# A change to a kernel

A Trainium2 kernel in raw Bass. Each change is traced through the code before it is run; then its result is given, and at the end why.

## The inputs

The reference program's inputs, by name, type and shape:

~~~text
x: float32 [1250, 768]
src: int32 [41250]
dst: int32 [41250]
L0_gnn_Wsrc: float32 [2, 768, 768]
L0_gnn_bsrc: float32 [2, 768]
L0_gnn_Wdst: float32 [2, 768, 768]
L0_gnn_bdst: float32 [2, 768]
L0_gnn_attn: float32 [2, 8, 96]
L0_gnn_ln_w: float32 [2, 768]
L0_gnn_ln_b: float32 [2, 768]
L0_gnn_on_w: float32 [768]
L0_gnn_on_b: float32 [768]
L0_mix_W_qkv: float32 [768, 2304]
L0_mix_b_qkv: float32 [2304]
L0_mix_W_out: float32 [768, 768]
L0_mix_b_out: float32 [768]
L0_ffn_in_weight: float32 [384, 768]
L0_ffn_in_bias: float32 [384]
L0_ffn_out_weight: float32 [384, 768]
~~~

## The kernel

This version passes the check below. Parts that the changes do not touch are left out, as marked.

~~~python
from contextlib import ExitStack, contextmanager
import concourse.bass as bass
from concourse import mybir
F32, BF16, I32 = mybir.dt.float32, mybir.dt.bfloat16, mybir.dt.int32
ALU, ACT, AX = mybir.AluOpType, mybir.ActivationFunctionType, mybir.AxisListType
P = 128
N, D, E = 1250, 768, 41250
LAYERS, H = 2, 8
HD = D // H
NT = -(-N // P)
FULL = N // P
LAST = N - FULL * P
KC = D // P
HALF = D // 2
HK = P // H
HW = HD + 1
# ... lines 17 to 19 left out
HM = 4
HH = H // HM
G = 4
ME = G * P
TILE_BITS = 7
UNROLL = 4
S = 32
QS = P // S
QS_BITS = 2
NS = NT * QS
TILES = (E + NS * (P - 1)) // P
NM = -(-TILES // G)
COLS = -(-NM * G // P)
# ... lines 33 to 42 left out
MIX_D = 64
# ... lines 44 to 46 left out
EP, ER = 125, E // 125
# ... lines 48 to 50 left out
    def __init__(self, engine, sem, at=0):
        self.engine, self.sem, self.at = engine, sem, at
    def __call__(self, instruction):
        self.at = self.at + 1
# ... lines 55 to 57 left out
    def sb(name, shape, dtype=F32):
        return ctx.enter_context(nc.sbuf_tensor(name, shape, dtype))
# ... lines 60 to 75 left out
class Norm:
    SIGNALS = ["stats_done", "order", "applied"]
    def __init__(self, sb, name, sems, count=NT):
# ... lines 79 to 97 left out
    def scales(self, step):
# ... lines 99 to 103 left out
        step(dve.tensor_tensor(self.dev[:], means, self.mean[:].unsqueeze(2).broadcast_to([P, n, 4]), ALU.subtract))
# ... lines 105 to 115 left out
    def apply(self, dve, data, gain, offset):
        if gain is None:
            with dve.Fori(0, NT) as t:
                dve.tensor_scalar(rows_of(data, t), rows_of(data, t), self.mean[:, bass.ds(t, 1)], self.rstd[:, bass.ds(t, 1)],
                                  ALU.subtract, ALU.mult).then_inc(self.applied, 1)
            dve.wait_ge(self.applied, NT)
        else:
            with dve.Fori(0, NT) as t:
                dve.scalar_tensor_tensor(rows_of(data, t), rows_of(data, t), self.mean[:, bass.ds(t, 1)], gain[:],
                                         ALU.subtract, ALU.mult).then_inc(self.applied, 1)
# ... lines 126 to 130 left out
def load_and_norm(x, nc, nodes, ident, iota_p, node_of, iota_row, row_valid, head_mask, head_rows, quarter_mask, **_):
    with ExitStack() as ctx:
# ... lines 133 to 136 left out
        with nc.Block() as block:
# ... lines 138 to 143 left out
            def _(pool):
                pool.memset(ident[:], 0.0).then_inc(made, 1)
                pool.memset(row_valid[:], 1.0).then_inc(made, 1)
                pool.wait_ge(made, 2)
                pool.affine_select(out=ident[:], in_=ident[:], compare_op=ALU.not_equal, fill=1.0, base=0,
# ... lines 149 to 161 left out
            def _(dve):
                dve.memset(nodes[:, FULL, :], 0.0).then_inc(pad_zero, 1)
                dve.wait_ge(made, 4)
                dve.tensor_reduce(head_mask[:], by_head(ident[:]), AX.XY, ALU.add).then_inc(pad_zero, 1)
                quarters = ident[:].rearrange("p (j a m) -> p j a m", j=QS, m=HM)[:, :, 0:HH, :]
# ... lines 167 to 170 left out
                dve.tensor_copy(head_rows[:].rearrange("p (m d) -> p m d", m=HM), head_of[:].unsqueeze(2).broadcast_to([P, HM, S])).then_inc(pad_zero, 1)
# ... lines 172 to 174 left out
def pad_and_check(src, dst, nc, src_pad, dst_pad, unsorted, **_):
    with ExitStack() as ctx:
        sb = allocator(nc, ctx)
        zeros = sb("pc_zeros", [1, ME], I32)
        here_i, next_i = sb("pc_here_i", [EP, ER], I32), sb("pc_next_i", [EP, ER], I32)
        here, after, falls = sb("pc_here", [EP, ER]), sb("pc_after", [EP, ER]), sb("pc_falls", [EP, ER])
# ... lines 181 to 184 left out
        with nc.Block() as block:
# ... lines 186 to 205 left out
            def _(dve):
# ... lines 207 to 210 left out
                step(dve.tensor_copy(after[:], next_i[:]))
                step(dve.tensor_tensor(falls[:], here[:], after[:], ALU.is_gt))
# ... lines 213 to 321 left out
        at = j * NM
# ... lines 323 to 327 left out
def index_edges(dst, nc, ident, iota_p, node_of, iota_row, src_index, dst_local, first_dst, still_first, block_of, sum_of,
                src_pad, dst_pad, local_rows, global_rows, run_flags, block_list, **_):
    with ExitStack() as ctx:
        sb = allocator(nc, ctx)
        before = sb("ix_before", [1, 1])
        dst_i, dst_f, junk = sb("ix_dst_i", [EP, ER], I32), sb("ix_dst_f", [EP, ER]), sb("ix_junk", [EP, ER])
        count, ones = sb("ix_count", [EP, NS]), sb("ix_ones", [EP, P])
        start = sb("ix_start", [P, NS + 1])
        first = sb("ix_first", [P, NS + 1])
        size, size_i, none = sb("ix_size", [P, NS]), sb("ix_size_i", [P, NS], I32), sb("ix_none", [P, NS])
        tile_no, step_to = sb("ix_tile_no", [P, COLS]), sb("ix_step", [P, NS - 1])
        passed, part = sb("ix_passed", [P, COLS, NS - 1]), sb("ix_part", [P, COLS, NS - 1])
        quarter = sb("ix_quarter", [P, COLS], I32)
        blk, blk_i, shift = sb("ix_blk", [P, COLS]), sb("ix_blk_i", [P, COLS], I32), sb("ix_shift", [P, COLS])
# ... lines 342 to 349 left out
        spare = sb("ix_spare", [1, G])
# ... lines 351 to 357 left out
        with nc.Block() as block:
            @block.sync
            def _(sp):
# ... lines 361 to 370 left out
                sp.dma_start(block_of[:].rearrange("o (m j) -> o m j", j=G), block_list[0:G * NM].rearrange("(o j m) -> o m j", o=1, j=G),
# ... lines 372 to 387 left out
            def _(pe):
                pe.wait_ge(counted, 1)
                pe.matmul(ps[:, 0, 0:NS], ones[:], count[:], start=True, stop=True).then_inc(summed, 1)
                pe.wait_ge(cols_ready, 2)
                for c in range(COLS):
                    for k, what in enumerate((rows[:, c, 0, :], local[:, c, :])):
                        pe.transpose(ps[:, 1 + k, c * P:(c + 1) * P], what, ident[:]).then_inc(summed, 1)
# ... lines 395 to 400 left out
            def _(dve):
# ... lines 402 to 406 left out
                dve.memset(first[:, 0:1], 0.0).then_inc(order, 1)
# ... lines 408 to 411 left out
                for b in range(NS):
# ... lines 413 to 416 left out
                step(dve.tensor_copy(start[:, 1:], ps[:, 0, 0:NS]))
                step(dve.tensor_tensor(size[:], start[:, 1:], start[:, 0:NS], ALU.subtract))
# ... lines 419 to 422 left out
                step(dve.tensor_tensor_scan(first[:, 1:], none[:], size[:], 0.0, ALU.add, ALU.add))
                step(dve.tensor_tensor(passed[:], over(first[:, 1:NS], COLS), tile_no[:].unsqueeze(2).broadcast_to([P, COLS, NS - 1]), ALU.is_le))
# ... lines 425 to 431 left out
                step(dve.tensor_tensor(step_to[:], first[:, 1:NS], first[:, 0:NS - 1], ALU.subtract))
                step(dve.tensor_scalar(step_to[:], step_to[:], float(-P), None, ALU.mult))
                step(dve.tensor_tensor(step_to[:], step_to[:], start[:, 1:NS], ALU.add))
                step(dve.tensor_tensor(step_to[:], step_to[:], start[:, 0:NS - 1], ALU.subtract))
                step(dve.tensor_tensor(part[:], passed[:], over(step_to[:], COLS), ALU.mult))
                step(dve.tensor_reduce(base[:], part[:], AX.X, ALU.add))
                step(dve.tensor_scalar(shift[:], tile_no[:], float(P), None, ALU.mult))
                step(dve.tensor_tensor(base[:], base[:], shift[:], ALU.add))
# ... lines 440 to 442 left out
                step(dve.tensor_tensor(step_to[:], start[:, 2:], start[:, 1:NS], ALU.subtract))
# ... lines 444 to 446 left out
                step(dve.tensor_tensor(valid[:], end[:], base[:], ALU.subtract))
                step(dve.tensor_scalar(shift[:], blk[:], float(-S), 1.0, ALU.mult, ALU.add))
# ... lines 449 to 455 left out
                step(dve.tensor_tensor(local[:], rows[:, :, 1, :], shift[:].unsqueeze(2).broadcast_to([P, COLS, P]), ALU.add))
# ... lines 457 to 469 left out
                step(dve.tensor_copy(row[:].rearrange("p m j -> p (m j)"), block_of[:]))
# ... lines 471 to 474 left out
                step(dve.tensor_scalar(spare[:], iota_row[0:1, 0:G], float(NS - 1), None, ALU.add))
                step(dve.tensor_tensor(diff[:], spare[:].unsqueeze(1).broadcast_to([1, NM, G]), row[:], ALU.subtract))
# ... lines 477 to 479 left out
                step(dve.tensor_copy(sum_of[:], row[:].rearrange("p m j -> p (m j)")))
# ... lines 481 to 489 left out
def persistent(nc, sb):
    def dram(name, shape, dtype=F32):
        return nc.dram_tensor(name, shape, dtype).ap()
    return dict(
        nc=nc,
        ident=sb("ident", [P, P]),
# ... lines 496 to 500 left out
        head_rows=sb("head_rows", [P, P]),
        quarter_mask=sb("quarter_mask", [P, 2, G * HH]),
        row_valid=sb("row_valid", [P, NT]),
        src_index=sb("src_index", [P, NM + UNROLL, G], I32),
        dst_local=sb("dst_local", [P, NM, G], BF16),
        block_of=sb("block_of", [1, NM * G], I32),
        sum_of=sb("sum_of", [1, NM * G], I32),
# ... lines 508 to 523 left out
def project(layer, Wsrc, bsrc, Wdst, bdst, attn, dst_rows, sems, nc, ident, nodes, table, **_):
    with ExitStack() as ctx:
        sb = allocator(nc, ctx)
        weights = [sb(f"pr_w{s}", [P, KC, D]) for s in range(2)]
# ... lines 528 to 535 left out
        turned = ctx.enter_context(nc.psum_tensor("pr_turned", [P, 2 * BANK], F32))
# ... lines 537 to 547 left out
        with nc.Block() as block:
            @block.sync
            def _(sp):
# ... lines 551 to 553 left out
                for s, (w, loaded) in enumerate(((Wsrc, src_w_loaded), (Wdst, dst_w_loaded))):
                    sp.dma_start(weights[s][:], w.rearrange("l k n -> (l k) n")[bass.ds(layer * D, D), :]
# ... lines 556 to 598 left out
            def _(pe):
                def turn(t, b):
                    pe.wait_ge(node_ready, t + 1)
                    pe.wait_ge(node_t_ready, t + 1)
                    for c in range(KC):
                        last = pe.transpose(turned[:, c * P:(c + 1) * P], node[b][:, c * P:(c + 1) * P], ident[:])
# ... lines 605 to 613 left out
                def tile(t, b, more=True):
                    pe.wait_ge(node_t_ready, t + 2)
                    product(t, b, weights[0], src_w_loaded, src_ps, src_taken, src_done)
                    if more:
                        turn(t + 1, 1 - b)
                    product(t, b, weights[1], dst_w_loaded, dst_ps, dst_taken, dst_done)
# ... lines 620 to 623 left out
                turn(0, 0)
# ... lines 625 to 628 left out
                tile(NT - 1, 1, more=False)
            @block.vector
            def _(dve):
# ... lines 632 to 640 left out
                with dve.Fori(0, NT // 2) as i:
                    for b in range(2):
# ... lines 643 to 645 left out
                        for row, ps, offset, taken, done in ((src_row[b], src_ps, bias[0], src_taken, src_done),
                                                             (dst_row, dst_ps, bias[1], dst_taken, dst_done)):
                            dve.wait_ge(done, t + 1)
                            for half in range(2):
                                heads = slice(half * H // 2, (half + 1) * H // 2)
                                step(dve.tensor_tensor(by_head(row[:, 0:D])[:, heads], ps[:, half, 0:HALF].rearrange("p (h g r) -> p h g r", h=H // 2, r=QUAD),
# ... lines 652 to 658 left out
                                dve.sem_inc(row_ready, 1)
                        for s in range(SPLIT - 1):
                            dve.wait_ge(split_done, 3 * t + s + 1)
                            step(dve.tensor_tensor(dst_row[:], dst_row[:], parts[b][:, s, :], ALU.subtract))
                            dve.sem_inc(split_ready, 1)
                        dve.wait_ge(split_done, 3 * t + 3)
BANKS = 4
SCANS = 4
ADDS = 2 * G
EXPS = 1 + G
TAIL = 3
LOOPS = (NM - TAIL) // UNROLL
assert LOOPS * UNROLL + TAIL == NM
def landed(layer, b, rounds):
    return 16 * G * (layer * len(range(b, NM, UNROLL)) + rounds)
def places_of(nc, engine, places, m, macros, count=NS):
    return nc.values_load_multi_w_load_instructions(places[0:1, bass.ds(m * G, macros * G)], engines=(engine,), min_val=0, max_val=count - 1,
                                                    skip_runtime_bounds_check_because="a count of the blocks before the last one, or a spare one")[1]
def macro(i, k):
    return i * UNROLL + k, k % UNROLL, i + k // UNROLL
def attend(layer, sums, table, attn, local_rows, global_rows, run_flags, src_index, dst_local, first_dst, still_first, block_of, sum_of,
           iota_row, node_of, ident, head_mask, head_rows, quarter_mask, dst_rows, sems, nc, **_):
    with ExitStack() as ctx:
        sb = allocator(nc, ctx)
        rows = [sb(f"at_rows{b}", [P, G, TX]) for b in range(UNROLL)]
        index = [sb(f"at_index{b}", [P, G], I32) for b in range(UNROLL)]
        place = [sb(f"at_place{b}", [SP_ROWS, ME], BF16) for b in range(UNROLL)]
        relu = [sb(f"at_relu{c}", [P, ME]) for c in range(KC)]
# ... lines 687 to 693 stand in the diff
        lined = sb("at_lined", [P, G, S])
        spread = sb("at_spread", [P, G, H, S])
# ... lines 696 to 702 stand in the diff
        total = [ctx.enter_context(nc.psum_tensor(f"at_total{b}", [P, BANK], F32)) for b in range(2)]
        (attn_loaded, attn_turned, attn_ready, cleared, index_ready, index_seen, place_ready, turned_done, bent, heads_done, scanned,
         raised, dropped, turned_back, weights_ready, lined_ready, spread_ready, totalled, added, firsts, ends_loaded, merge_ready, merged,
         merge_seen) = names = [nc.alloc_semaphore("at_" + s) for s in (
             "attn_loaded", "attn_turned", "attn_ready", "cleared", "index_ready", "index_seen", "place_ready", "turned_done", "bent",
             "heads_done", "scanned", "raised", "dropped", "turned_back", "weights_ready", "lined_ready", "spread_ready", "totalled", "added",
             "firsts", "ends_loaded", "merge_ready", "merged", "merge_seen")]
        gathered = [nc.alloc_semaphore(f"at_gathered{b}") for b in range(UNROLL)]
        local_loaded = [nc.alloc_semaphore(f"at_local_loaded{b}") for b in range(UNROLL)]
        flags_loaded = [nc.alloc_semaphore(f"at_flags_loaded{b}") for b in range(UNROLL)]
        sems += [*names, *local_loaded, *flags_loaded]
        def chunk(b, c):
            return (b * KC + c) % BANKS
        def head_row(j):
            return heads[j * S:j * S + H, 0:P]
        def part(j):
            return total[j // 2][:, j % 2 * HH * HX:(j % 2 + 1) * HH * HX].rearrange("p (k d) -> p k d", k=HH)
        with nc.Block() as block:
            @block.sync
            def _(sp):
                for c in range(KC):
                    sp.dma_start(attn_rows[c:c + 1, :], attn.rearrange("l h d -> (l h d)")[bass.ds(layer * D, D)]
                                 .rearrange("(h c g r) -> c g h r", c=KC, g=HK // QUAD, r=QUAD)[c:c + 1]).then_inc(attn_loaded, 16)
                def load_local(m, b):
                    sp.dma_start(place[b][:], local_rows[bass.ds(m, 1)].rearrange("o j e -> o (j e)").broadcast_to([SP_ROWS, ME])).then_inc(local_loaded[b], 16)
                def load_flags(m, b):
                    sp.dma_start(flags[b][:].rearrange("p k e -> p (k e)"),
                                 run_flags[bass.ds(m, 1)].rearrange("o j f -> (o j) f").unsqueeze(1).broadcast_to([G, S, 2 * P])).then_inc(flags_loaded[b], 16)
                def reload(m, b):
                    sp.wait_ge(turned_done, m * KC + KC)
                    load_local(m + UNROLL, b)
                    sp.wait_ge(scanned, m * SCANS + (SCANS + 2))
                    load_flags(m + UNROLL, b)
                for b in range(UNROLL):
                    load_local(b, b)
                    load_flags(b, b)
                for j in range(G):
                    quarter, first, last = slice(j * S, (j + 1) * S), 1 + j * NM * P, (j + 1) * NM * P
                    sp.dma_start(cont_b[quarter], run_flags[0:1, j, 0:1].broadcast_to([S, 1])).then_inc(ends_loaded, 16)
                    for k, at in enumerate((first, last)):
                        sp.dma_start(ends[quarter, k:k + 1], global_rows[at:at + 1].rearrange("(o e) -> o e", o=1).broadcast_to([S, 1])).then_inc(ends_loaded, 16)
                with sp.Fori(0, LOOPS - 1) as i:
                    for b in range(UNROLL):
                        reload(i * UNROLL + b, b)
                for m in range((LOOPS - 1) * UNROLL, NM - UNROLL):
                    reload(m, m % UNROLL)
            @block.gpsimd
            def _(pool):
                def gather(m, b, paced=True):
                    pool.wait_ge(index_ready, m + 1)
                    for j in range(G):
                        if paced and j == 1:
                            pool.wait_ge(scanned, (m - 3) * SCANS + (SCANS + 1))
                        if paced and j == 2:
                            pool.wait_ge(scanned, (m - 3) * SCANS + (SCANS + 3))
                        if paced and j == 3:
                            pool.wait_ge(spread_ready, m - 2)
                        pool.sem_inc(index_seen, 1)
                        pool.indirect_dma_start(rows[b][:, j, :], None, table,
                                                bass.IndirectOffsetOnAxis(index[b][:, j:j + 1], 0)).then_inc(gathered[b], 16)
                for b in range(UNROLL):
                    gather(b, b, paced=False)
                with pool.Fori(1, LOOPS) as i:
                    for b in range(UNROLL):
                        gather(i * UNROLL + b, b)
                for m in range(LOOPS * UNROLL, NM):
                    gather(m, m % UNROLL)
                for b in range(UNROLL):
                    pool.wait_ge(gathered[b], landed(layer, b, len(range(b, NM, UNROLL))))
            @block.scalar
            def _(act):
                def bend(m, b, c, first=False):
                    if not first:
                        act.wait_ge(heads_done, m)
                    act.wait_ge(turned_done, m * KC + (c + 1))
                    act.activation(relu[c][:], turned[chunk(b, c)][:], ACT.Relu).then_inc(bent, 1)
# ... lines 779 to 803 stand in the diff
                act.sem_inc(bent, BANKS)
                slot(macro(0, 0), None, first=True)
                slot(macro(0, 1), macro(0, 0))
                with act.Fori(0, LOOPS) as i:
                    for b in range(UNROLL):
                        slot(macro(i, b + 2), macro(i, b + 1))
                slot(macro(LOOPS, 2), macro(LOOPS, 1))
                slot(None, macro(LOOPS, 2))
                act.wait_ge(merged, 1)
                for j in range(1, G):
                    act.activation(merge[:, j], back[:, 0:2 * G * HH].rearrange("p (s j k) -> p j s k", s=2, j=G)[:, j], ACT.Exp,
                                   scale=first_dst[:, j:j + 1]).then_inc(merge_seen, 1)
            @block.tensor
            def _(pe):
                def turn_chunk(m, b, round, at, c):
                    if c == 0:
                        pe.wait_ge(gathered[b], landed(layer, b, round + 1))
                        pe.wait_ge(place_ready, m + 1)
                    pe.wait_ge(bent, m * KC + (c + 1))
                    for j in range(G):
                        into = turned[chunk(b, c)][:, j * P:(j + 1) * P]
                        pe.matmul(into, dst_rows[:, bass.ds(at[j], 1), c * P:(c + 1) * P].rearrange("p o d -> p (o d)"),
                                  place[b][:, j * P:(j + 1) * P], start=True, stop=False)
                        last = pe.matmul(into, rows[b][:, j, c * P:(c + 1) * P], ident[:],
                                         is_transpose=True, start=False, stop=True)
                    last.then_inc(turned_done, 1)
                def sum_heads(m, b):
                    pe.wait_ge(scanned, m * SCANS + SCANS)
                    for j in range(G):
                        pe.matmul(head_row(j), rows[b][:, j, D + 1::QUAD], ident[:], start=True, stop=False)
                    for c in range(KC):
                        pe.wait_ge(bent, m * KC + (BANKS + c + 1))
                        for j in range(G):
                            last = pe.matmul(head_row(j), attn_mask[:, c, :], relu[c][:, j * P:(j + 1) * P], start=False, stop=c == KC - 1)
# ... lines 838 to 847 stand in the diff
                    pe.wait_ge(added, m * ADDS + (pair + 1) * ADDS // 2)
                    for j in (2 * pair, 2 * pair + 1):
                        for h in range(H):
# ... lines 851 to 889 stand in the diff
                pe.matmul(back[:, 0:2 * G * HH], head_rows[:], gap[:].rearrange("p s k -> p (s k)"), start=True, stop=True).then_inc(merged, 1)
            @block.vector
            def _(dve):
                def build_place(m, b, round):
                    dve.wait_ge(local_loaded[b], 16 * (round + 1))
                    dve.tensor_scalar(place[b][:], place[b][:], node_of[0:SP_ROWS], None, ALU.is_equal).then_inc(place_ready, 1)
                def line_up(m, fresh):
                    if not fresh:
                        dve.wait_ge(spread_ready, m)
                    dve.tensor_tensor(lined[:], over(iota_row[:, 0:S], G),
# ... lines 900 to 918 stand in the diff
                    dve.tensor_tensor(spread[:], lined[:].unsqueeze(2).broadcast_to([P, G, H, S]),
                                      weight[:].rearrange("p (j h) -> p j h", j=G).unsqueeze(3).broadcast_to([P, G, H, S]), ALU.mult).then_inc(spread_ready, 1)
                def add_total(m, b, j, at):
                    dve.wait_ge(totalled, m * 2 + (j // 2 + 1))
                    if j == 0:
                        dve.wait_ge(weights_ready, m * EXPS + 2 * EXPS)
                        dve.wait_ge(added, m * ADDS + ADDS)
                    into = sums[:, bass.ds(at[j], 1), :].rearrange("p o (k d) -> p (o k) d", k=HH)
                    for k in range(HH):
                        dve.scalar_tensor_tensor(into[:, k], into[:, k], factor[b % 2][:, j, k:k + 1], part(j)[:, k, 0:HW],
# ... lines 929 to 954 stand in the diff
                dve.memset(sums[:], 0.0).then_inc(cleared, 1)
                dve.memset(heads[:, 0:P], 0.0).then_inc(cleared, 1)
                dve.memset(left[1][:], -FAR).then_inc(cleared, 1)
                dve.memset(first_max[:], -FAR).then_inc(cleared, 1)
                step = Link(dve, cleared, 4)
                dve.wait_ge(attn_turned, 1)
                step(dve.tensor_scalar(attn_col[:], back[:, 0:KC], 1.0 - SLOPE, None, ALU.mult))
# ... lines 962 to 980 stand in the diff
                step(dve.tensor_copy(cont[:], cont_b[:]))
                step(dve.tensor_tensor(single[:], ends[:, 0:1], ends[:, 1:2], ALU.not_equal))
                step(dve.tensor_scalar(single[:], single[:], -FAR, None, ALU.mult))
                carry = left[(NM - 1) % 2]
                for j in range(1, G):
                    here, there = slice((j - 1) * S, j * S), slice(j * S, (j + 1) * S)
                    if j == 1:
                        step(dve.tensor_copy(reached[there], carry[here, P - 1:P]))
                    else:
                        step(dve.scalar_tensor_tensor(apart[here], known[here], single[here], carry[here, P - 1:P], ALU.add, ALU.max))
                        step(dve.tensor_copy(reached[there], apart[here]))
                    step(dve.tensor_tensor(known[there], reached[there], cont[there], ALU.add))
                step(dve.tensor_tensor(apart[:], known[:], first_max[:], ALU.subtract))
                step(dve.tensor_scalar(gap[:].rearrange("p s k -> p (s k)"), quarter_mask[:].rearrange("p s k -> p (s k)"), apart[:], 0.0, ALU.mult, ALU.max))
                dve.sem_inc(merge_ready, 1)
                dve.wait_ge(merge_seen, G - 1)
                dve.wait_ge(added, NM * ADDS + ADDS)
                at = places_of(nc, mybir.EngineType.DVE, block_of, 0, 1)
                for j in range(1, G):
# ... lines 1000 to 1009 stand in the diff
    with ExitStack() as ctx:
        sb = allocator(nc, ctx)
        norm = Norm(sb, "norm1", [nc.alloc_semaphore(s) for s in Norm.names("norm1")])
        gain, offset = sb("el_gain", [P, D]), sb("el_offset", [P, D])
        bend = [sb(f"el_bend{b}", [P, NT // 2 * HH, HD]) for b in range(2)]
        moved = sb("el_moved", [P, NT, D])
        inverse = sb("el_inverse", [P, NS * HH])
        loaded, order, mean_ready, below, exp_done, elu_done, first_moved, last_moved, added = names = [nc.alloc_semaphore("el_" + s) for s in (
            "loaded", "order", "mean_ready", "below", "exp_done", "elu_done", "first_moved", "last_moved", "added")]
        sems += [*names, norm.stats_done, norm.order, norm.applied]
        UNITS, PART = 2 * QS, NT // 2
        MOVES = HM * 16
        heads = moved[:].rearrange("p t (g m d) -> p (t g) m d", g=HH, m=HM)
        means = sums[:].rearrange("p s (g d) -> p (s g) d", g=HH)
        def rows_at(u):
            at = (u % QS * NT + u // QS * PART) * HH
            return slice(at, at + PART * HH)
        with nc.Block() as block:
            @block.sync
            def _(sp):
                sp.dma_start(gain[:], ln_w[bass.ds(layer, 1), :].broadcast_to([P, D])).then_inc(loaded, 16)
                sp.dma_start(offset[:], ln_b[bass.ds(layer, 1), :].broadcast_to([P, D])).then_inc(loaded, 16)
                for u in range(UNITS):
                    q, at = u % QS, u // QS * PART * HH
                    sp.wait_ge(elu_done, u + 3)
                    for m in range(HM):
                        sp.dma_start(heads[q * S:(q + 1) * S, at:at + PART * HH, m, :],
                                     means[m * S:(m + 1) * S, rows_at(u), 0:HD]).then_inc(first_moved if u < QS else last_moved, 16)
            @block.scalar
            def _(act):
                for u in range(UNITS):
                    act.wait_ge(mean_ready, u + 1)
                    act.wait_ge(elu_done, u + 1)
                    act.activation(bend[u % 2][:], means[:, rows_at(u), 0:HD], ACT.Relu, scale=-1.0).then_inc(below, 1)
                    act.wait_ge(below, u + 1)
                    act.activation(bend[u % 2][:], bend[u % 2][:], ACT.Exp, scale=-1.0).then_inc(exp_done, 1)
            @block.vector
            def _(dve):
                step = Link(dve, order)
                step(dve.tensor_scalar(inverse[:], means[:, 0:NS * HH, HD], TINY, None, ALU.max))
                step(dve.reciprocal(inverse[:], inverse[:]))
                def average(u):
                    features = means[:, rows_at(u), 0:HD]
                    dve.tensor_tensor(features, features, inverse[:, rows_at(u)].unsqueeze(2)
                                      .broadcast_to([P, PART * HH, HD]), ALU.mult).then_inc(mean_ready, 1)
                def elu(u):
                    features = means[:, rows_at(u), 0:HD]
                    dve.wait_ge(exp_done, u + 1)
                    dve.scalar_tensor_tensor(features, features, 0.0, bend[u % 2][:], ALU.max, ALU.add).then_inc(elu_done, 1)
# ... lines 1059 to 1072 left out
def attention_layers(Wsrc, bsrc, Wdst, bdst, attn, ln_w, ln_b, k):
    nc, sems = k["nc"], []
    with nc.Fori(0, LAYERS) as layer:
        with ExitStack() as ctx:
            with ExitStack() as inner:
                dst_rows = inner.enter_context(nc.sbuf_tensor("dst_rows", [SP_ROWS, NS, D], BF16, side="right"))
                project(layer, Wsrc, bsrc, Wdst, bdst, attn, dst_rows, sems, **k)
                sums = allocator(nc, ctx)("sums", [P, NS + G - 1, HH * HW])
# ... lines 1081 to 1087 left out
def mix(x, W_qkv, b_qkv, W_out, b_out, on_b, nc, ident, nodes, row_valid, x_mix, **_):
    W_KV = 2 * D
    with ExitStack() as ctx:
        sb = allocator(nc, ctx)
# ... lines 1092 to 1094 left out
        with ExitStack() as inner:
# ... lines 1096 to 1101 left out
            turned = inner.enter_context(nc.psum_tensor("mx_turned", [P, 2 * BANK], F32))
# ... lines 1103 to 1110 left out
            with nc.Block() as block:
# ... lines 1112 to 1117 left out
                def _(act):
# ... lines 1119 to 1126 left out
                    def key_exp(t):
                        act.wait_ge(low_ready, t + 1)
                        act.activation(key_low[:], key_low[:], ACT.Exp).then_inc(exp_done, 1)
# ... lines 1130 to 1143 left out
                def _(pe):
                    def turn(t, b):
                        pe.wait_ge(node_ready, t + 1)
                        pe.wait_ge(turned_free, t + 1)
                        for c in range(KC):
                            last = pe.transpose(turned[:, c * P:(c + 1) * P], node[b][:, c * P:(c + 1) * P], ident[:])
# ... lines 1150 to 1166 left out
                    def tile(t, b, first=False, final=False):
                        pe.wait_ge(node_t_ready, t + 1)
                        product(t, b, 0, key_ps, key_taken, key_done)
                        if not final:
                            turn(t + 1, 1 - b)
# ... lines 1172 to 1174 left out
                        if not first:
                            keys_by_values(t - 1, 1 - b)
                    pe.sem_inc(node_t_free, 2)
                    turn(0, 0)
                    pe.wait_ge(w_loaded, 32)
                    tile(0, 0, first=True)
# ... lines 1181 to 1186 left out
                def _(dve):
# ... lines 1188 to 1194 left out
                    def add_kv(t, step):
                        dve.wait_ge(kv_done, t + 1)
                        into = kv[:].rearrange("p (s a) d -> p s (a d)", s=2)
                        step(dve.tensor_tensor(into, kv_ps[:, :, 0:3 * (P + 1)], into, ALU.add))
                        dve.sem_inc(kv_taken, 1)
                    def tile(t, b, first=False):
                        step = Link(dve, order, 0) if first else Link(dve, order, t * STEPS - 1)
# ... lines 1202 to 1218 left out
                        if not first:
                            add_kv(t - 1, step)
                    tile(0, 0, first=True)
# ... lines 1222 to 1227 left out
        with ExitStack() as inner:
# ... lines 1229 to 1244 left out
            with nc.Block() as block:
# ... lines 1246 to 1289 left out
                def _(act):
                    with act.Fori(0, PAIRS // 2) as i:
                        for b in range(2):
                            f = i * 2 + b
                            for n, (at, size) in enumerate(CUTS):
                                r = (b * CH + n) % 2
                                act.wait_ge(q_low, f * CH + n + 1)
                                act.activation(low[r][:, 0:size], low[r][:, 0:size], ACT.Exp).then_inc(q_exp, 1)
                @block.vector
                def _(dve):
# ... lines 1300 to 1314 left out
                    def pairs(i, final=False):
                        for b in range(2):
                            f = i * 2 + b
                            step = Link(dve, order2, f * STEPS + 2)
                            for a in range(0, P, MIX_D):
                                head = kv[a:a + MIX_D, bass.ds(f, 1), :].rearrange("p o d -> p (o d)")
                                step(dve.tensor_copy(pair_kv[b][a:a + MIX_D, a:a + MIX_D], head[:, a:a + MIX_D]))
                                step(dve.tensor_copy(pair_sum[b][a:a + MIX_D, a:a + MIX_D], head[:, P:P + 1].broadcast_to([MIX_D, MIX_D])))
# ... lines 1323 to 1399 left out
PARTS = ((0, 3), (3, 3), (6, 4))
def finish(on_w, in_weight, in_bias, out_weight, out, nc, ident, nodes, x_mix, **_):
    with ExitStack() as ctx:
        sb = allocator(nc, ctx)
# ... lines 1404 to 1409 left out
        shift = sb("fi_shift", [P, NT])
        node_t = [sb(f"fi_node_t{b}", [P, KC, P]) for b in range(2)]
        hidden = [sb(f"fi_hidden{b}", [P, HC, P]) for b in range(2)]
        turned = ctx.enter_context(nc.psum_tensor("fi_turned", [P, 2 * BANK], F32))
        hidden_ps = [ctx.enter_context(nc.psum_tensor(f"fi_hidden_ps{b}", [P, BANK], F32)) for b in range(2)]
        out_ps = [ctx.enter_context(nc.psum_tensor(f"fi_out_ps{b}", [P, 2, BANK], F32)) for b in range(2)]
        (gain_loaded, w_in_loaded, w_out_loaded, w_turned, w_ready, stats_done, order, applied, scaled, node_ready, turned_done, node_t_ready,
         hidden_done, hidden_ready, out_done, added, stored) = ctx.enter_context(signals(nc, ["fi_" + s for s in (
             "gain_loaded", "w_in_loaded", "w_out_loaded", "w_turned", "w_ready", "stats_done", "order", "applied", "scaled", "node_ready",
# ... lines 1419 to 1421 left out
        with nc.Block() as block:
# ... lines 1423 to 1440 left out
            def _(act):
                def normalize(g):
                    first, n = PARTS[g]
                    act.wait_ge(scaled, g + 1)
                    for t in range(first, first + n):
                        act.activation(nodes[:, t, :], y[:, t, :], ACT.Identity, bias=shift[:, t:t + 1],
                                       scale=norm_y[g].rstd[:, t - first:t - first + 1]).then_inc(node_ready, 1)
# ... lines 1448 to 1475 left out
            def _(pe):
                def turn(t):
# ... lines 1478 to 1480 left out
                    for c in range(KC):
                        last = pe.transpose(turned[:, c * P:(c + 1) * P], nodes[:, t, c * P:(c + 1) * P], ident[:])
# ... lines 1483 to 1502 left out
                for c in range(HC):
                    if c:
                        pe.wait_ge(w_ready, c)
                    for n in range(KC):
                        last = pe.transpose(turned[:, n * P:(n + 1) * P], w_in_rows[:, c, n * P:(n + 1) * P], ident[:])
                    last.then_inc(w_turned, 1)
                pe.wait_ge(w_ready, HC)
                turn(0)
                turn(1)
                hide(0)
                pe.wait_ge(w_out_loaded, 32)
                for t in range(NT):
                    if t + 2 < NT:
                        turn(t + 2)
# ... lines 1517 to 1520 left out
            def _(dve):
                step, seen = Link(dve, order), Link(dve, stats_done)
                def measure(norm, data, first):
                    for t in range(norm.count):
                        for half in range(2):
                            dve.bn_stats(norm.stats[:, 2 * t + half, :], data[:, first + t, half * HALF:(half + 1) * HALF]).then_inc(stats_done, 1)
# ... lines 1527 to 1529 left out
                def sum_up(g):
                    first, n = PARTS[g]
# ... lines 1532 to 1534 left out
                    for t in range(n):
                        dve.scalar_tensor_tensor(nodes[:, first + t, :], nodes[:, first + t, :], norm_h[g].mean[:, t:t + 1], gain[:],
                                                 ALU.subtract, ALU.mult).then_inc(applied, 1)
                    for t in range(n):
                        dve.wait_ge(applied, 2 * first + t + 1)
                        dve.scalar_tensor_tensor(y[:, first + t, :], nodes[:, first + t, :], norm_h[g].rstd[:, t:t + 1], y[:, first + t, :],
                                                 ALU.mult, ALU.add).then_inc(applied, 1)
                    dve.wait_ge(applied, 2 * (first + n))
                def scale(g):
                    first, n = PARTS[g]
                    measure(norm_y[g], y, first)
                    step(dve.scalar_tensor_tensor(shift[:, first:first + n], norm_y[g].mean[:], -1.0, norm_y[g].rstd[:], ALU.mult, ALU.mult))
                    dve.sem_inc(scaled, 1)
# ... lines 1548 to 1593 left out
~~~

## The check

Each version is built for the chip and then run in the instruction-level simulator with its race detector on. The run must end, and the outputs must be finite and agree with the reference within bounds. A version can fail by a data race, a semaphore race, a deadlock, NaN or inf, wrong values, a read of memory that it has not written, or a refusal by the build. The simulator fills memory that was never written with NaN and refuses most reads of bytes that still belong to an earlier tile.

## Change 1, to the kernel above

~~~diff
--- before.py
+++ after.py
@@ -687,7 +687,7 @@
         attn_col, attn_mask, attn_rows = sb("at_attn_col", [P, KC]), sb("at_attn_mask", [P, KC, H]), sb("at_attn_rows", [KC, P])
         flags = [sb(f"at_flags{b}", [P, 2, P], BF16) for b in range(UNROLL)]
         left = [sb(f"at_left{b}", [P, P]) for b in range(2)]
-        right = sb("at_right", [P, P])
+        right, shifted = sb("at_right", [P, P]), sb("at_shifted", [P, P])
         rise, drop, first_max = sb("at_rise", [P, 1]), sb("at_drop", [P, G * HH]), sb("at_first_max", [P, 1])
         weight = sb("at_weight", [P, G * H])
         factor = [sb(f"at_factor{b}", [P, G, HH]) for b in range(2)]
@@ -696,7 +696,7 @@
         reached, known, apart = sb("at_reached", [P, 1]), sb("at_known", [P, 1]), sb("at_apart", [P, 1])
         cont_b, cont, single, ends = sb("at_cont_b", [P, 1], BF16), sb("at_cont", [P, 1]), sb("at_single", [P, 1]), sb("at_ends", [P, 2])
         gap, merge = sb("at_gap", [P, 2, G * HH]), sb("at_merge", [P, G, 2, HH])
-        scaled = [sb(f"at_scaled{k}", [P, HW]) for k in range(HH)]
+        scaled = [spread[:].rearrange("p j h d -> p (j h d)")[:, k * HW:(k + 1) * HW] for k in range(HH)]
         turned = [ctx.enter_context(nc.psum_tensor(f"at_turned{c}", [P, BANK], F32)) for c in range(BANKS)]
         heads = ctx.enter_context(nc.psum_tensor("at_heads", [P, BANK], F32))
         back = ctx.enter_context(nc.psum_tensor("at_back", [P, BANK], F32))
@@ -779,25 +779,29 @@
                 def drops(m, b):
                     act.wait_ge(scanned, m * SCANS + (SCANS + 2))
                     act.activation(rise[:], left[(b + 1) % 2][:, P - 1:P], ACT.Identity, bias=right[:, 0:1], scale=-1.0).then_inc(raised, 1)
-                    act.wait_ge(raised, m + 1)
+                    act.wait_ge(raised, m + 2)
                     act.activation(drop[:], quarter_mask[:, 0], ACT.Relu, scale=rise[:]).then_inc(dropped, 1)
-                def exponents(m, b):
-                    act.wait_ge(turned_back, m + 1)
+                def weights(m):
+                    act.wait_ge(turned_back, 2 * m + 1)
                     act.activation(weight[:].rearrange("p (j h) -> p j h", j=G), back[:, 0:P].rearrange("p (j r) -> p j r", j=G)[:, :, 0:H],
                                    ACT.Exp).then_inc(weights_ready, 1)
+                def factors(m, b):
+                    act.wait_ge(turned_back, 2 * m + 2)
                     for j in range(G):
                         act.activation(factor[b % 2][:, j, :], back[:, P + j * HH:P + (j + 1) * HH], ACT.Exp,
                                        scale=first_dst[:, bass.ds(m * G + j, 1)]).then_inc(weights_ready, 1)
                 def slot(turn, head, first=False, fresh=False):
                     if turn:
-                        for c in range(3):
-                            bend(turn[0], turn[1], c, first)
+                        bend(turn[0], turn[1], 0, first)
+                        bend(turn[0], turn[1], 1, first)
                     if head:
                         drops(head[0], head[1])
+                        weights(head[0])
                     if turn:
+                        bend(turn[0], turn[1], 2, first)
                         bend(turn[0], turn[1], 3, first)
                     if head:
-                        exponents(head[0], head[1])
+                        factors(head[0], head[1])
                     if turn:
                         bend(turn[0], turn[1], 4, first)
                         bend(turn[0], turn[1], 5, first)
@@ -838,10 +842,10 @@
                     last.then_inc(heads_done, 1)
                 def turn_back(m):
                     pe.wait_ge(weights_ready, m * EXPS + EXPS)
+                    pe.wait_ge(scanned, m * SCANS + (SCANS + 3))
+                    pe.transpose(back[:, 0:P], shifted[:], ident[:]).then_inc(turned_back, 1)
                     pe.wait_ge(dropped, m + 1)
-                    pe.wait_ge(scanned, m * SCANS + 2 * SCANS)
-                    pe.matmul(back[:, P:P + G * HH], head_rows[:], drop[:], start=True, stop=True)
-                    pe.transpose(back[:, 0:P], right[:], ident[:]).then_inc(turned_back, 1)
+                    pe.matmul(back[:, P:P + G * HH], head_rows[:], drop[:], start=True, stop=True).then_inc(turned_back, 1)
                 def messages(m, b, pair):
                     if pair == 0:
                         pe.wait_ge(spread_ready, m + 1)
@@ -851,39 +855,33 @@
                             last = pe.matmul(part(j)[h % HM * S:(h % HM + 1) * S, h // HM, :], spread[:, j, h, :],
                                              rows[b][:, j, :].rearrange("p (g h r) -> p h g r", h=H, r=QUAD)[:, h], start=True, stop=True)
                     last.then_inc(totalled, 1)
-                def slot(turn, head, message, at=None):
+                def slot(turn, head, message):
                     if turn:
-                        turn_chunk(*turn, at, 0)
+                        at = places_of(nc, mybir.EngineType.PE, block_of, turn[0], 1)
                     if message:
                         for pair in range(2):
                             messages(message[0], message[1], pair)
                     if head:
                         sum_heads(head[0], head[1])
                     if turn:
-                        for c in range(1, 4):
+                        for c in range(3):
                             turn_chunk(*turn, at, c)
                     if head:
                         turn_back(head[0])
                     if turn:
-                        for c in range(4, KC):
+                        for c in range(3, KC):
                             turn_chunk(*turn, at, c)
-                def load(m, macros):
-                    at = places_of(nc, mybir.EngineType.PE, block_of, m, macros)
-                    return [at[k * G:(k + 1) * G] for k in range(macros)]
                 pe.sem_inc(weights_ready, EXPS)
                 pe.sem_inc(added, ADDS)
                 pe.wait_ge(attn_loaded, 16 * KC)
                 pe.transpose(back[:, 0:KC], attn_rows[:], ident[0:KC, 0:KC]).then_inc(attn_turned, 1)
                 pe.wait_ge(attn_ready, 1)
-                at = load(0, 2)
-                slot(macro(0, 0), None, None, at[0])
-                slot(macro(0, 1), macro(0, 0), None, at[1])
+                slot(macro(0, 0), None, None)
+                slot(macro(0, 1), macro(0, 0), None)
                 with pe.Fori(0, LOOPS) as i:
-                    at = load(i * UNROLL + 2, UNROLL)
                     for b in range(UNROLL):
-                        slot(macro(i, b + 2), macro(i, b + 1), macro(i, b), at[b])
-                at = load(LOOPS * UNROLL + 2, 1)
-                slot(macro(LOOPS, 2), macro(LOOPS, 1), macro(LOOPS, 0), at[0])
+                        slot(macro(i, b + 2), macro(i, b + 1), macro(i, b))
+                slot(macro(LOOPS, 2), macro(LOOPS, 1), macro(LOOPS, 0))
                 slot(None, macro(LOOPS, 2), macro(LOOPS, 1))
                 slot(None, None, macro(LOOPS, 2))
                 pe.wait_ge(merge_ready, 1)
@@ -900,19 +898,18 @@
                                       rows_of(dst_local, m).unsqueeze(2).broadcast_to([P, G, S]), ALU.is_equal).then_inc(lined_ready, 1)
                 def scan_left(m, b, round):
                     dve.wait_ge(heads_done, m + 1)
+                    dve.wait_ge(raised, m + 1)
                     dve.wait_ge(flags_loaded[b], 16 * (round + 1))
                     dve.tensor_tensor_scan(left[b % 2][:], flags[b][:, 0, :], heads[:, 0:P], left[(b + 1) % 2][:, P - 1:P],
                                            ALU.add, ALU.max).then_inc(scanned, 1)
                 def scan_right(m, b):
                     dve.wait_ge(scanned, m * SCANS + (SCANS + 1))
                     dve.tensor_tensor_scan(right[:, ::-1], flags[b][:, 1, ::-1], left[b % 2][:, ::-1], -FAR, ALU.add, ALU.max).then_inc(scanned, 1)
+                def shift(m):
+                    dve.wait_ge(scanned, m * SCANS + (SCANS + 2))
+                    dve.tensor_tensor(shifted[:], heads[:, 0:P], right[:], ALU.subtract).then_inc(scanned, 1)
                 def first_maximum(m):
-                    dve.wait_ge(scanned, m * SCANS + (SCANS + 2))
                     dve.scalar_tensor_tensor(first_max[:], right[:, 0:1], still_first[:, bass.ds(m, 1)], first_max[:], ALU.add, ALU.max).then_inc(scanned, 1)
-                def shift(m):
-                    dve.wait_ge(scanned, m * SCANS + (SCANS + 3))
-                    dve.wait_ge(raised, m + 1)
-                    dve.tensor_tensor(right[:], heads[:, 0:P], right[:], ALU.subtract).then_inc(scanned, 1)
                 def spread_out(m, b):
                     dve.wait_ge(lined_ready, m + 1)
                     dve.wait_ge(weights_ready, m * EXPS + (EXPS + 1))
@@ -929,26 +926,23 @@
                                                  ALU.mult, ALU.add).then_inc(added, 1)
                 def copy_index(m, b):
                     dve.tensor_copy(index[b][:], rows_of(src_index, m)).then_inc(index_ready, 1)
-                def slot(turn, head, message, after=None, at=None, fresh=False, more=False):
+                def slot(head, message, after=None, fresh=False, more=False):
+                    if message:
+                        at = places_of(nc, mybir.EngineType.DVE, sum_of, message[0], 1, NS + G - 1)
                     if after:
                         build_place(*after)
                     if head:
                         line_up(head[0], fresh)
                     if message:
-                        add_total(message[0], message[1], 0, at)
-                        add_total(message[0], message[1], 1, at)
+                        for j in range(G):
+                            add_total(message[0], message[1], j, at)
                     if more:
-                        dve.wait_ge(totalled, message[0] * 2 + 2)
                         copy_index(message[0] + UNROLL, message[1])
                     if head:
                         scan_left(*head)
                         scan_right(head[0], head[1])
+                        shift(head[0])
                         first_maximum(head[0])
-                        shift(head[0])
-                    if message:
-                        add_total(message[0], message[1], 2, at)
-                        add_total(message[0], message[1], 3, at)
-                    if head:
                         spread_out(head[0], head[1])
                 for b in range(UNROLL):
                     copy_index(b, b)
@@ -962,19 +956,18 @@
                 for c in range(KC):
                     step(dve.tensor_scalar(attn_mask[:, c, :], head_mask[:], attn_col[:, c:c + 1], None, ALU.mult))
                 dve.sem_inc(scanned, SCANS)
+                dve.sem_inc(raised, 1)
                 dve.sem_inc(attn_ready, 1)
                 for m in range(2):
                     build_place(*macro(0, m))
-                slot(macro(0, 0), None, None, macro(0, 2))
-                slot(macro(0, 1), macro(0, 0), None, None, fresh=True)
+                slot(None, None, macro(0, 2))
+                slot(macro(0, 0), None, None, fresh=True)
                 with dve.Fori(0, LOOPS) as i:
-                    at = places_of(nc, mybir.EngineType.DVE, sum_of, i * UNROLL, UNROLL, NS + G - 1)
                     for b in range(UNROLL):
-                        slot(macro(i, b + 2), macro(i, b + 1), macro(i, b), macro(i, b + 3), at[b * G:(b + 1) * G], more=True)
-                at = places_of(nc, mybir.EngineType.DVE, sum_of, LOOPS * UNROLL, TAIL, NS + G - 1)
-                slot(macro(LOOPS, 2), macro(LOOPS, 1), macro(LOOPS, 0), None, at[0:G])
-                slot(None, macro(LOOPS, 2), macro(LOOPS, 1), None, at[G:2 * G])
-                slot(None, None, macro(LOOPS, 2), None, at[2 * G:3 * G])
+                        slot(macro(i, b + 1), macro(i, b), macro(i, b + 3), more=True)
+                slot(macro(LOOPS, 1), macro(LOOPS, 0))
+                slot(macro(LOOPS, 2), macro(LOOPS, 1))
+                slot(None, macro(LOOPS, 2))
                 step = Link(dve, firsts)
                 dve.wait_ge(ends_loaded, 16 * 3 * G)
                 step(dve.memset(known[:], 0.0))
@@ -1000,10 +993,10 @@
                     spare = sums[:, NS + j - 1, :].rearrange("p (k d) -> p k d", k=HH)
                     into = sums[:, bass.ds(at[j], 1), :].rearrange("p o (k d) -> p (o k) d", k=HH)
                     for k in range(HH):
-                        dve.tensor_scalar(scaled[k][:], spare[:, k], merge[:, j, 0, k:k + 1], None, ALU.mult).then_inc(firsts, 1)
+                        dve.tensor_scalar(scaled[k], spare[:, k], merge[:, j, 0, k:k + 1], None, ALU.mult).then_inc(firsts, 1)
                     dve.wait_ge(firsts, step.at + HH)
                     for k in range(HH):
-                        dve.scalar_tensor_tensor(into[:, k], into[:, k], merge[:, j, 1, k:k + 1], scaled[k][:], ALU.mult, ALU.add).then_inc(firsts, 1)
+                        dve.scalar_tensor_tensor(into[:, k], into[:, k], merge[:, j, 1, k:k + 1], scaled[k], ALU.mult, ALU.add).then_inc(firsts, 1)
                     step.at += 2 * HH
                     dve.wait_ge(firsts, step.at)
 def end_layer(layer, sums, ln_w, ln_b, sems, nc, nodes, **_):
~~~

### Trace

1. Hunks in order.
- 687: new SBUF `shifted` [P, P] fp32.
- 696: `scaled[k]` become views of `spread`, columns k·97 to (k+1)·97.
- 779: ACT `drops` waits `raised >= m+2`; `exponents` splits into `weights` (`turned_back >= 2m+1`) and `factors` (`2m+2`); slot reordered; PSUM `back`.
- 838: PE `turn_back` transposes `shifted`, then the `drop` matmul; two `turned_back` increments.
- 851: PE slot loads `at` per macro; chunk 0 moves after `sum_heads`; `turn_back` after chunk 2.
- 900: `scan_left` waits `raised >= m+1`; `shift` writes `shifted` and precedes `first_maximum`.
- 929: DVE slot does four `add_total`, then `copy_index`, then scans; a `totalled` wait is removed.
- 962: `dve.sem_inc(raised, 1)`; new slot arguments.
- 1000: `scaled[k]` without `[:]`.

2. Constants. NT=10, NS=40, TILES=(41250+5080)//128=361, NM=91, LOOPS=22, KC=6, HH=2, HW=97, EXPS=5, ADDS=8. `spread` has 4·8·32=1024 columns; 194 are used by `scaled`. `shifted` adds 512 bytes per partition, `scaled` frees 776.

3. `raised`. The pre-increment gives 1. `rise(m)` brings it to m+2, which `drops` waits for: 2 at m=0, 92 at m=90. `scan_left(m)` waits m+1, so `rise(m-1)` is complete. Is `left[b%2]` overwritten early? `rise(m-1)` reads `left[b%2]` (written by macro m-2) and is the reader to clear; that wait clears it. `scan_right(m)` overwrites `right`, also read by `rise(m-1)`, and waits on `scan_left(m)`'s increment. Could the wait `raised >= 1` be met by `rise(0)` instead? `rise(0)` needs `scanned >= 6`, which comes from scans issued after the pre-increment on DVE, so only one increment can meet it.

4. `scanned`. Start 4; per macro: left 4m+5, right 4m+6, shift 4m+7, first_max 4m+8. `shift` waits 4m+6, PE `turn_back` waits 4m+7: 7 at m=0, 367 at m=90. `first_maximum` has no wait of its own, but sits behind `shift`'s `wait_ge(scanned, 4m+6)` on the same queue, so `right` is complete. Its previous read-modify-write of `first_max` and its read of `right` are covered through `sum_heads(m+1)` waiting 4m+8, then `heads_done`, then `scan_left(m+1)`. The same 4m+8 wait protects `heads` from being overwritten under `shift`. `reload` waits 4m+6 and the pool pacing waits 4(m-3)+5 and +7 still exist as values.

5. `shifted` reuse. Can `shift(m+1)` overwrite it under transpose(m)? `spread_out(m)` waits `weights_ready >= 5m+6`, the increment of `weights(m)`, which waited `turned_back >= 2m+1`. That wait precedes `shift(m+1)` on DVE, which settles it.

6. `weight`, `drop`, `rise`, `factor`. `weights(m+1)` overwrites `weight` read by `spread_out(m)`: PE `messages(m)` waits `spread_ready >= m+1` ahead of transpose(m+1) in the same slot. `drop(m+1)` overwrites what the matmul(m) read: `factors(m)` waited 2m+2 earlier on ACT. `rise(m+1)` against `drop(m)`'s scale read: PE waited `dropped >= m+1` before increment 2m+2. `factor[b%2]` of m+2 against `add_total(m)`: `messages(m+1)` pair 1 waits `added >= 8(m+1)+8`, all adds of m, and precedes `turn_back(m+2)`. All four are ordered.

7. `copy_index(m+4)` after the removed wait. `add_total(m, j=2)` waits `totalled >= 2m+2`, the same value, earlier in the slot. So `messages(m)` finished, hence the gather that read `index[b]` landed. No loss.

8. Deadlock? PE slot (turn m+1, head m, message m-1): `messages(m-1)` needs `spread_out(m-1)` and adds of m-2, both from the previous DVE slot. `sum_heads(m)` needs bends of m, all from the previous ACT slot. Chunks 0..2 wait `bent >= 6(m+1)+c+1`, which with the 4 pre-increments is met by bends of macro m. `turn_back(m)` needs `shift(m)`; DVE first does `add_total(m-1)`, needing `totalled` from this PE slot's start and `factors(m-1)` from the previous ACT slot. ACT: bends 0,1, `drops`, `weights`, bends 2,3, `factors`, bends 4,5. PE chunk 3 needs `bent >= 6(m+1)+4`, bend 5 of m; chunk 4 needs bend 0 of m+1; chunk 5 bend 1. All are earlier. Bend 3 needs chunk 3, which follows the `drop` matmul needing `dropped`, already issued. Gather(m+4) paced on `spread_ready >= m+2` is `spread_out(m+1)`, well before turn m+4. No cycle appears.

9. PSUM bank `back`. It is [P, BANK] fp32, one bank. Lines in order on PE:
`pe.transpose(back[:, 0:P], shifted[:], ...).then_inc(turned_back, 1)`,
`pe.wait_ge(dropped, m + 1)`,
`pe.matmul(back[:, P:P + G * HH], ...)`.
ACT order: `drops(m)`, then `weights(m)` reading `back[:, 0:P]` once `turned_back >= 2m+1`. Is the matmul into columns 128..135 kept apart from that read? At m=0: `drop` increments `dropped` to 1; ACT next waits `turned_back >= 1`; PE transposes, increments, finds `dropped >= 1` met, and issues the matmul. ACT starts its Exp read off the same increment. The matmul does not wait for `weights_ready >= 6`, and the read does not wait for `turned_back >= 2`. Both span all 128 partitions of the same bank, at disjoint columns. The Trainium skill, PSUM — Partial Sum Buffer, states that two engines on one bank and quadrant collide even at different addresses, and that guarding must be by bank. In the old code a single increment sat on the last PE write, so ACT read only after both. The split removes that order. The pair is unordered at m=0 and on every macro up to 90.

10. Other `back` uses. Transpose(m+1) waits `weights_ready >= 5(m+1)+5`, all five ACT reads of m, so that edge is guarded. `factors(m)` follows both PE writes. The final merge matmul waits `merge_ready`, after DVE's last `add_total` waited `weights_ready >= 5·90+10`. The `start=True` matmul clears only written-bits; nothing accumulates in `back`.

11. `scaled` on `spread`. Last reader: `messages(90)`; `add_total(90, j=2)` waits `totalled >= 182` before the tail. Last writer `spread_out(90)` finished before `messages(90)` began. `scaled[k]` is written by `tensor_scalar` before it is read, with `wait_ge(firsts, step.at + HH)` between. Operands are fp32 SBUF starting at partition 0. Closed by the `totalled` wait.

12. `places_of` per slot. PE indices reach macro 21·4+5=89 in the loop and 90 in the tail; DVE message reaches 87, then 88..90. All lie below NM·G=364 entries. Four values live per load instead of sixteen, so register demand falls. DVE `slot(None, None, macro(0, 2))` maps to `after`, building place 2 as before.

13. Weighing. Counts, reuse of SBUF buffers and progress all close. The one open fault is the PE matmul into `back[:, P:P+G*HH]` unordered against ACT's `weights` read of `back[:, 0:P]` in the same bank, present from macro 0 of layer 0 whatever the schedule. The bytes are disjoint, so the outcome depends on the detector tracking banks, which the check's failure list includes. The forecast is a data race, a PSUM bank conflict on `at_back`.

Verdict before the run: it fails with a data race (chance of passing: 14 in 100).

### Result

The version failed with a data race.

~~~text
PsumBankConflict: PSUM bank conflict (core 0): PE WRITE(at_back) and the earlier Activation READ(at_back) both use PSUM bank 5, partitions 0-31, and nothing orders them: the earlier instruction is Activation instruction #130 and engine PE is only synchronized with Activation instructions through #129.
Prior Instruction I-3810 : ACT Activation wait:S[at_turned_back]>=1 out=[dt.float32@at_weight_set:[[32, 128], [1, 32]]] in=[dt.float32@at_back_set:[[512, 128], [32, 4], [1, 8]], 0, 1, 0] func=ActivationFunctionType.Exp  update:S[at_weights_ready]++1
Current Instruction I-4564 :  PE Matmult wait:S[at_dropped]>=1 out=[dt.float32@at_back_set+128:[[512, 128], [1, 8]]] in=[dt.float32@at_drop_set:[[8, 128], [1, 8]], dt.float32@head_rows_set:[[128, 128], [1, 128]]] start_tensor_calc=True stop_tensor_calc=True tile_size=(128, 128) tile_position=(0, 0)  update:S[at_turned_back]++1
~~~

## Trying a fix

Step 9 found this fault. Activation instruction #130 is its `weights` read, released by `at_turned_back` >= 1, and the PE Matmult into `at_back_set+128` waits only `at_dropped` >= 1. The repair must hold that matmul until `weights(m)` has raised `weights_ready` to 5m+6.

~~~diff
--- before.py
+++ after.py
@@ -846,4 +846,5 @@
                     pe.transpose(back[:, 0:P], shifted[:], ident[:]).then_inc(turned_back, 1)
                     pe.wait_ge(dropped, m + 1)
+                    pe.wait_ge(weights_ready, m * EXPS + (EXPS + 1))
                     pe.matmul(back[:, P:P + G * HH], head_rows[:], drop[:], start=True, stop=True).then_inc(turned_back, 1)
                 def messages(m, b, pair):
~~~

`weights_ready` starts at 5 and reaches 5m+6 only when `weights(m)` has completed, so its read of bank 5 ends before the matmul. `factors(m)` already waits for 2m+2. The new wait closes no cycle: ACT runs `weights(m)` before bend 2 and needs only the transpose. Uncounted increments come from later ACT reads gated by this matmul. The remaining risk is a hidden fault in the reordered slots, where the trace's other steps appear to hold. Chance of passing: 87 in 100.

The patched version passed the check.

The run confirms that ordering the matmul after the `weights` read clears the conflict and leaves no other fault that the check sees; the patched version was not run on a chip. The patch cures the fault and keeps the split. It gives up the overlap of that read with the matmul. Issuing the matmul before the transpose, with `weights` waiting for the transpose's increment as before the change, would also order them, but `weights` would again wait for both writes.

## Why change 1 failed

The rule that decides the case is in the Trainium skill, PSUM — Partial Sum Buffer: two engines on one bank and 32-partition quadrant collide even at different addresses. Before the change the matmul came first and the single increment sat on the transpose, so ScalarE read after both writes.

By the same page a chip would be harmed when the two overlap: error status 1004 and likely wrong values in `weight` (not run).

The trace in hindsight. The forecast was right, and step 9 decided it. One clause of step 13 is false: the check's failure list names a data race but says nothing of banks. The doubt in that step, whether the detector tracks banks rather than bytes, is settled: it reports a bank conflict between disjoint columns. Step 9 took `BANK` as one bank from a left-out line; the message's row of 512 and its single bank number agree with that. Step 12's remark on register demand rested on unseen builder behaviour. The patched version keeps the waits that steps 3 to 7 and 11 rest on.

To carry over. When one completion increment after several TensorE writes into a PSUM tile is split so that a reader starts earlier, check every remaining write into that bank against the early read, by bank and quadrant rather than by column.
